# A change to a kernel

A Trainium2 kernel in raw Bass. Each change is traced through the code before it is run; then its result is given, and at the end why.

## The inputs

From the reference program:

~~~python
kernel_name = 'mk_dlrm_tower_d1_rec_r8_4e91fe'
~~~

The reference program's inputs, by name, type and shape:

~~~text
dense_ctx: float32 [512, 16]
ids: int32 [512, 39]
tbl_0: float32 [125000, 16]
tbl_1: float32 [1250, 16]
tbl_2: float32 [1000, 16]
tbl_3: float32 [1000, 16]
tbl_4: float32 [1250, 16]
tbl_5: float32 [12500, 16]
tbl_6: float32 [12500, 16]
tbl_7: float32 [1250, 16]
tbl_8: float32 [1000, 16]
tbl_9: float32 [1250, 16]
tbl_10: float32 [1000, 16]
tbl_11: float32 [1000, 16]
tbl_12: float32 [1000, 16]
tbl_13: float32 [12500, 16]
tbl_14: float32 [12500, 16]
tbl_15: float32 [1000, 16]
tbl_16: float32 [1000, 16]
tbl_17: float32 [1250, 16]
tbl_18: float32 [12500, 16]
tbl_19: float32 [125000, 16]
tbl_20: float32 [1250, 16]
tbl_21: float32 [1250, 16]
tbl_22: float32 [12500, 16]
tbl_23: float32 [12500, 16]
tbl_24: float32 [125000, 16]
tbl_25: float32 [1000, 16]
tbl_26: float32 [1000, 16]
tbl_27: float32 [1250, 16]
tbl_28: float32 [12500, 16]
tbl_29: float32 [125000, 16]
tbl_30: float32 [1250, 16]
tbl_31: float32 [1250, 16]
tbl_32: float32 [12500, 16]
tbl_33: float32 [125000, 16]
tbl_34: float32 [125000, 16]
tbl_35: float32 [12500, 16]
tbl_36: float32 [125000, 16]
tbl_37: float32 [125000, 16]
tbl_38: float32 [1000, 16]
W_top1: float32 [400, 512]
b_top1: float32 [512]
W_top2: float32 [512, 256]
b_top2: float32 [256]
W_top3: float32 [256, 1]
L0_rec_w0: float32 [1521, 128]
L0_rec_w1: float32 [4992, 128]
L0_rec_w2: float32 [4992, 128]
L0_rec_b0: float32 [128]
L0_rec_b1: float32 [128]
L0_rec_b2: float32 [128]
~~~

## The kernel

This version passes the check below.

~~~python
from contextlib import ExitStack
import concourse.bass as bass
from concourse import mybir
ALU = mybir.AluOpType
ACT = mybir.ActivationFunctionType
F32 = mybir.dt.float32
F32R = mybir.dt.float32r
I32 = mybir.dt.int32
AX_X = mybir.AxisListType.X
P = 128
BATCH = 512
FIELDS = 39
EMB = 16
UNITS = 128
LAYERS = 3
TILE_B = 32
TILES = BATCH // TILE_B
N = TILE_B * EMB
GROUP = P // TILE_B
GROUPS = -(-FIELDS // GROUP)
LAST_GROUP = FIELDS - GROUP * (GROUPS - 1)
SHIFTS = FIELDS // 2 + 1
PER_STEP = 3
STEPS0 = -(-SHIFTS // PER_STEP)
SHIFT_OF = [[PER_STEP * k + j + 1 for j in range(PER_STEP)] for k in range(STEPS0 - 1)] + [[SHIFTS - 1, 0]]
WIDE = PER_STEP * FIELDS
NARROW = 2 * FIELDS
XT_ROWS = FIELDS + SHIFTS - 1
def spread(total, chunks):
    return [total * (c + 1) // chunks - total * c // chunks for c in range(chunks)]
CH = 3
CHUNKS = FIELDS // CH
SPLIT_IN = spread(18, CHUNKS) + [0] + spread(18, CHUNKS - 1)
SPLIT = {k: [CH * c + r for c in range(CHUNKS) for r in range(SPLIT_IN[(k - 1) * CHUNKS + c])] for k in (1, 2)}
WHOLE = {k: [m for m in range(FIELDS) if m not in SPLIT[k]] for k in (1, 2)}
ZSLOTS = 3
USLOTS = 4
ZSTEPS = 2 * CHUNKS
UNITS_BEFORE = [sum(SPLIT_IN[:s]) for s in range(ZSTEPS + 1)]
USTEPS = UNITS_BEFORE[-1]
NORMS = LAYERS * TILES
TOP1, TOP2 = 512, 256
DENSE = 16
def build(nc, ids_in, base_in, table, xt, dense_t, w0a, w0b, ws_in, wf_in, b0, b1, b2,
          wt1, bt1, wt2, bt2, wt3, out):
    ctx = ExitStack()
    with ctx:
        def sb(name, shape, dt=F32):
            return ctx.enter_context(nc.sbuf_tensor(name, shape, dt))
        def pb(name):
            return ctx.enter_context(nc.psum_tensor(name, [P, N], F32))
        def sem(name):
            return ctx.enter_context(nc.semaphore(name))
        ids_sb = sb("ids_sb", [P, TILES * GROUPS], I32)
        base_sb = sb("base_sb", [P, GROUPS], I32)
        rows_of = sb("rows_of", [P, GROUPS], I32)
        gathered = sb("gathered", [P, GROUPS, EMB])
        x3 = sb("x3", [WIDE, N])
        xr = sb("xr", [WIDE, STEPS0, N])
        z0 = xr
        xb = sb("xb", [P, FIELDS, N])
        z = sb("z", [P, ZSLOTS, CH, N])
        zh = sb("zh", [P, USLOTS, N], F32R)
        zl = sb("zl", [P, USLOTS, N], F32R)
        w0_sb = sb("w0_sb", [WIDE, STEPS0, UNITS])
        wf = [None] + [sb(f"w{k}f", [P, len(WHOLE[k]), UNITS]) for k in (1, 2)]
        wh = [None] + [sb(f"w{k}h", [P, len(SPLIT[k]), UNITS], F32R) for k in (1, 2)]
        wl = [None] + [sb(f"w{k}l", [P, len(SPLIT[k]), UNITS], F32R) for k in (1, 2)]
        w0m = z[:, :, :, :].rearrange("p a b n -> p (a b n)")[0:WIDE, 0:STEPS0 * UNITS].rearrange(
            "p (k o) -> p k o", k=STEPS0)
        STAGED = {1: CHUNKS - 8, 2: CHUNKS - 4}
        staged = [None] + [
            xb[:, CH * STAGED[k]:CH * (STAGED[k] + 4), :].rearrange("p m n -> p (m n)")[:, 0:len(SPLIT[k]) * UNITS]
            .rearrange("p (m o) -> p m o", o=UNITS) for k in (1, 2)]
        bias = sb("bias", [P, LAYERS])
        ones = sb("ones", [P, P])
        traw = sb("traw", [P, N])
        sq = sb("sq", [P, N])
        ssum, dsum, root, inv, prod, half, rnorm = (
            sb(name, [P, TILE_B]) for name in ("ssum", "dsum", "root", "inv", "prod", "half", "rnorm"))
        feat = sb("feat", [P, LAYERS, BATCH])
        bt1_sb = sb("bt1_sb", [P, TOP1 // P])
        bt2_sb = sb("bt2_sb", [P, TOP2 // P])
        wt3_sb = sb("wt3_sb", [P, TOP2 // P])
        top = xb[:, :, :].rearrange("p m n -> p (m n)")
        wt1_sb = top[:, 0:LAYERS * TOP1].rearrange("p (k o) -> p k o", k=LAYERS)
        wt1d_sb = top[0:DENSE, LAYERS * TOP1:4 * TOP1]
        wt2_sb = top[:, 4 * TOP1:4 * TOP1 + 4 * TOP2].rearrange("p (k o) -> p k o", k=4)
        dense_sb = top[0:DENSE, 4 * TOP1 + 4 * TOP2:4 * TOP1 + 4 * TOP2 + BATCH]
        h1 = z[:, 0:2, :, :].rearrange("p a b n -> p (a b n)")[:, 0:4 * BATCH].rearrange("p (k b) -> p k b", k=4)
        h2 = z[:, 2, 0:2, :]
        y_sb = traw[0:1, :]
        acc = [pb(f"acc{k}") for k in range(LAYERS)]
        t_ps = [pb("t0_ps"), pb("t1_ps")]
        nrm = pb("nrm")
        ids_loaded = sem("ids_loaded")
        rows_ready = sem("rows_ready")
        rows_gathered = sem("rows_gathered")
        xt_written = sem("xt_written")
        w0a_loaded, w0b_loaded = sem("w0a_loaded"), sem("w0b_loaded")
        staged_loaded = [None, sem("staged1_loaded"), sem("staged2_loaded")]
        wf_loaded = sem("wf_loaded")
        wh_ready, wl_ready = sem("wh_ready"), sem("wl_ready")
        small_loaded = sem("small_loaded")
        w0_ready = sem("w0_ready")
        ones_ready = sem("ones_ready")
        x0_loaded = sem("x0_loaded")
        xb_loaded = [sem(f"xb_loaded{c}") for c in range(CHUNKS)]
        z0_ready = sem("z0_ready")
        acc0_ready = sem("acc0_ready")
        z_ready = sem("z_ready")
        whole_used = sem("whole_used")
        zh_ready, zl_ready = sem("zh_ready"), sem("zl_ready")
        unit_used = sem("unit_used")
        raw_ready = sem("raw_ready")
        ssum_ready = sem("ssum_ready")
        nrm_ready = sem("nrm_ready")
        root_ready = sem("root_ready")
        step_done = sem("step_done")
        t_ready = [sem("t0_ready"), sem("t1_ready")]
        feat_ready = sem("feat_ready")
        top_loaded = sem("top_loaded")
        h1_acc, h1_ready = sem("h1_acc"), sem("h1_ready")
        h2_acc, h2_ready = sem("h2_acc"), sem("h2_ready")
        y_acc, y_ready, y_written = sem("y_acc"), sem("y_ready"), sem("y_written")
        def slot_before(i, s):
            if s >= ZSLOTS:
                return i, s - ZSLOTS
            if isinstance(i, int) and i == 0:
                return None
            return i - 1, max(r for r in range(ZSTEPS) if r % ZSLOTS == s)
        def unit_slot_free(i, u):
            if isinstance(i, int) and i == 0 and u < USLOTS:
                return None
            return USTEPS * i + u - USLOTS + 1
        EVAC_AT, SUMS_AT, ADD_AT, ROOT_AT, NORM_AT = 1, 3, 3, 5, 6
        ADD0_AT = 3
        FIND_AT, GATHER_FROM = UNITS_BEFORE[CHUNKS] - 4, UNITS_BEFORE[CHUNKS]
        GATHERS = {GATHER_FROM: range(0, 6)} | {GATHER_FROM + 4 * n: [5 + n] for n in range(1, GROUPS - 5)}
        block = ctx.enter_context(nc.Block())
        @block.gpsimd
        def _(pool):
            nc.gpsimd.memset(ones[:, :], 1.0).then_inc(ones_ready, 1)
            pool.wait_ge(ids_loaded, 32)
            def find_rows(j):
                nc.gpsimd.tensor_tensor(rows_of[:, :], ids_sb[:, bass.ts(j, GROUPS)], base_sb[:, :],
                                        ALU.add).then_inc(rows_ready, 1)
            def gather(g):
                n = P if g < GROUPS - 1 else LAST_GROUP * TILE_B
                nc.gpsimd.indirect_dma_start(
                    gathered[0:n, g, :], None, table[:, :],
                    bass.IndirectOffsetOnAxis(rows_of[0:n, g:g + 1], 0)).then_inc(rows_gathered, 16)
            def tile(i, ahead=True):
                for s in range(ZSTEPS):
                    for r in range(SPLIT_IN[s]):
                        u = UNITS_BEFORE[s] + r
                        if ahead and u == FIND_AT:
                            pool.wait_ge(xt_written, 64 * (i + 2))
                            find_rows(i + 2)
                        if ahead and u == FIND_AT + 1:
                            pool.wait_ge(rows_ready, i + 3)
                        if ahead and u in GATHERS:
                            for g in GATHERS[u]:
                                gather(g)
                        n = unit_slot_free(i, u)
                        if n is not None:
                            pool.wait_ge(unit_used, n)
                        pool.wait_ge(zh_ready, USTEPS * i + u + 1)
                        nc.gpsimd.tensor_tensor(zl[:, u % USLOTS, :], z[:, s % ZSLOTS, r, :],
                                                zh[:, u % USLOTS, :].bitcast(F32),
                                                ALU.subtract).then_inc(zl_ready, 1)
            find_rows(0)
            pool.wait_ge(rows_ready, 1)
            for g in range(GROUPS):
                gather(g)
            pool.wait_ge(rows_gathered, 16 * GROUPS)
            find_rows(1)
            pool.wait_ge(xt_written, 64)
            pool.wait_ge(rows_ready, 2)
            for g in range(GROUPS):
                gather(g)
            tile(0)
            with pool.Fori(1, TILES - 2) as i:
                tile(i)
            with pool.Fori(TILES - 2, TILES) as i:
                tile(i, ahead=False)
        @block.sync
        def _(sp):
            sp.dma_start(ids_sb[:, :], ids_in).then_inc(ids_loaded, 16)
            sp.dma_start(base_sb[:, :], base_in).then_inc(ids_loaded, 16)
            sp.dma_start(w0m[:, :, :], w0b).then_inc(w0b_loaded, 16)
            sp.dma_start(w0_sb[:, :, :], w0a).then_inc(w0a_loaded, 16)
            def write_fields(j):
                sp.wait_ge(rows_gathered, 16 * GROUPS * (j + 1))
                for first, rows in ((0, FIELDS), (FIELDS, SHIFTS - 1)):
                    full, rest = divmod(rows, GROUP)
                    blk = xt[bass.ds(j, 1), first:first + rows, :].rearrange("a m n -> (a m) n")
                    sp.dma_start(blk[0:full * GROUP, :].rearrange("(g f) (b d) -> (f b) g d", f=GROUP, d=EMB),
                                   gathered[:, 0:full, :]).then_inc(xt_written, 16)
                    sp.dma_start(blk[full * GROUP:rows, :].rearrange("f (b d) -> (f b) d", d=EMB),
                                   gathered[0:rest * TILE_B, full, :]).then_inc(xt_written, 16)
            def load_layer0(i):
                sp.wait_ge(xt_written, 64 * (i + 1))
                blk = xt[bass.ds(i, 1), :, :].rearrange("a m n -> (a m) n")
                for j in range(PER_STEP):
                    sp.dma_start(x3[j * FIELDS:(j + 1) * FIELDS, :], blk[0:FIELDS, :]).then_inc(x0_loaded, 16)
                    src = bass.AP(blk.tensor, blk.offset + (j + 1) * N,
                                  [[N, FIELDS], [PER_STEP * N, STEPS0 - 1], [1, N]])
                    sp.dma_start(xr[j * FIELDS:(j + 1) * FIELDS, 0:STEPS0 - 1, :], src).then_inc(x0_loaded, 16)
                for j, s in enumerate(SHIFT_OF[-1]):
                    sp.dma_start(xr[j * FIELDS:(j + 1) * FIELDS, STEPS0 - 1, :],
                                 blk[s:s + FIELDS, :]).then_inc(x0_loaded, 16)
            def load_fields(i):
                later = not (isinstance(i, int) and i == 0)
                for c in range(CHUNKS):
                    if not later and c in STAGED.values():
                        k = 1 if c == STAGED[1] else 2
                        sp.wait_ge(wl_ready, k)
                    if later:
                        sp.wait_ge(z_ready, ZSTEPS * (i - 1) + CHUNKS + c + 1)
                    blk = xt[bass.ds(i, 1), c * CH:(c + 1) * CH, :].rearrange("a m n -> a (m n)")
                    sp.dma_start(xb[:, c * CH:(c + 1) * CH, :].rearrange("p m n -> p (m n)"),
                                 bass.AP(blk.tensor, blk.offset, [[0, P], [1, CH * N]])).then_inc(xb_loaded[c], 16)
            write_fields(0)
            load_layer0(0)
            load_fields(0)
            write_fields(1)
            sp.wait_ge(acc0_ready, 1)
            load_layer0(1)
            with sp.Fori(1, TILES - 1) as i:
                load_fields(i)
                write_fields(i + 1)
                load_layer0(i + 1)
            load_fields(TILES - 1)
            sp.wait_ge(z_ready, ZSTEPS * TILES)
            sp.dma_start(wt1_sb, wt1[0:LAYERS * P, :].rearrange("(k p) o -> p k o", p=P)).then_inc(top_loaded, 16)
            sp.dma_start(wt1d_sb, wt1[LAYERS * P:LAYERS * P + DENSE, :]).then_inc(top_loaded, 16)
            sp.dma_start(dense_sb, dense_t).then_inc(top_loaded, 16)
            sp.dma_start(wt2_sb, wt2.rearrange("(k p) o -> p k o", p=P)).then_inc(top_loaded, 16)
            sp.wait_ge(y_ready, 1)
            sp.dma_start(out.rearrange("b a -> a b"), y_sb).then_inc(y_written, 16)
            sp.wait_ge(y_written, 16)
        @block.scalar
        def _(act):
            for k, b in enumerate((b0, b1, b2)):
                act.dma_start(bias[:, k:k + 1], b.rearrange("(p a) -> p a", a=1)).then_inc(small_loaded, 16)
            for k in (1, 2):
                act.dma_start(staged[k], ws_in[k]).then_inc(staged_loaded[k], 16)
            for k in (1, 2):
                act.dma_start(wf[k][:, :, :], wf_in[k]).then_inc(wf_loaded, 16)
            act.dma_start(bt1_sb[:, :], bt1.rearrange("(k p) -> p k", p=P),
                          allow_slow_non_contiguous=True).then_inc(small_loaded, 16)
            act.dma_start(bt2_sb[:, :], bt2.rearrange("(k p) -> p k", p=P),
                          allow_slow_non_contiguous=True).then_inc(small_loaded, 16)
            act.dma_start(wt3_sb[:, :], wt3.rearrange("(k p) a -> p (k a)", p=P),
                          allow_slow_non_contiguous=True).then_inc(small_loaded, 16)
            act.wait_ge(small_loaded, 6 * 16)
            for k in (1, 2):
                act.wait_ge(staged_loaded[k], 16)
                nc.scalar.copy(wh[k][:, :, :], staged[k]).then_inc(wh_ready, 1)
            def evacuate(k, i, n):
                if k == 0:
                    act.wait_ge(acc0_ready, i + 1)
                else:
                    act.wait_ge(unit_used, USTEPS * i + UNITS_BEFORE[k * CHUNKS])
                if not (isinstance(n, int) and n == 0):
                    act.wait_ge(feat_ready, n)
                nc.scalar.activation(sq[:, :], acc[k][:, :], ACT.Square,
                                     bias=bias[:, k:k + 1]).then_inc(raw_ready, 1)
                nc.scalar.activation(traw[:, :], acc[k][:, :], ACT.Identity,
                                     bias=bias[:, k:k + 1]).then_inc(raw_ready, 1)
            def square_root(n):
                act.wait_ge(nrm_ready, n + 1)
                nc.scalar.activation(root[:, :], nrm[:, 0:TILE_B], ACT.Sqrt).then_inc(root_ready, 1)
            def high_parts(i, s):
                act.wait_ge(z_ready, ZSTEPS * i + s + 1)
                for r in range(SPLIT_IN[s]):
                    u = UNITS_BEFORE[s] + r
                    n = unit_slot_free(i, u)
                    if n is not None:
                        act.wait_ge(unit_used, n)
                    nc.scalar.copy(zh[:, u % USLOTS, :], z[:, s % ZSLOTS, r, :]).then_inc(zh_ready, 1)
            def tile(i, first=False, last=False):
                for s in range(ZSTEPS):
                    if s == EVAC_AT and not first:
                        evacuate(2, i - 1, 3 * i)
                    if s == ROOT_AT and not first:
                        square_root(3 * i)
                    if s == CHUNKS:
                        evacuate(1, i, 3 * i + 1)
                        square_root(3 * i + 1)
                    if s == CHUNKS + EVAC_AT and not last:
                        evacuate(0, i + 1, 3 * i + 2)
                    if s == CHUNKS + ROOT_AT and not last:
                        square_root(3 * i + 2)
                    high_parts(i, s)
            evacuate(0, 0, 0)
            square_root(0)
            tile(0, first=True)
            with act.Fori(1, TILES - 1) as i:
                tile(i)
            tile(TILES - 1, last=True)
            evacuate(2, TILES - 1, NORMS - 1)
            square_root(NORMS - 1)
            for j in range(TOP1 // P):
                act.wait_ge(h1_acc, j + 1)
                nc.scalar.activation(h1[:, j, :], acc[j % 3][:, :], ACT.Relu,
                                     bias=bt1_sb[:, j:j + 1]).then_inc(h1_ready, 1)
            for j in range(TOP2 // P):
                act.wait_ge(h2_acc, j + 1)
                nc.scalar.activation(h2[:, j, :], t_ps[j][:, :], ACT.Relu,
                                     bias=bt2_sb[:, j:j + 1]).then_inc(h2_ready, 1)
            act.wait_ge(y_acc, 1)
            nc.scalar.copy(y_sb, nrm[0:1, :]).then_inc(y_ready, 1)
        @block.vector
        def _(dve):
            def products0(i):
                dve.wait_ge(x0_loaded, 16 * 8 * (i + 1))
                for k in range(STEPS0):
                    n = WIDE if k < STEPS0 - 1 else NARROW
                    nc.vector.tensor_tensor(z0[0:n, k, :], x3[0:n, :], xr[0:n, k, :],
                                            ALU.mult).then_inc(z0_ready, 1)
            def products(i, k, c):
                s = (k - 1) * CHUNKS + c
                if c == 0:
                    dve.wait_ge(t_ready[k - 1], i + 1)
                if k == 1:
                    dve.wait_ge(xb_loaded[c], 16 * (i + 1))
                before = slot_before(i, s)
                if before is not None:
                    j, r = before
                    dve.wait_ge(whole_used, ZSTEPS * j + r + 1)
                    dve.wait_ge(zl_ready, USTEPS * j + UNITS_BEFORE[r + 1])
                nc.vector.tensor_tensor(
                    z[:, s % ZSLOTS, :, :],
                    t_ps[k - 1][:, :].rearrange("p (a n) -> p a n", a=1).broadcast_to([P, CH, N]),
                    xb[:, c * CH:(c + 1) * CH, :], ALU.mult).then_inc(z_ready, 1)
            def sums(n):
                dve.wait_ge(raw_ready, 2 * (n + 1))
                if not (isinstance(n, int) and n == 0):
                    dve.wait_ge(nrm_ready, n)
                nc.vector.tensor_reduce(ssum[:, :], sq[:, :].rearrange("p (b d) -> p b d", d=EMB),
                                        axis=AX_X, op=ALU.add).then_inc(ssum_ready, 1)
            def normalize(k, i, n):
                base = 5 * n
                dve.wait_ge(root_ready, n + 1)
                nc.vector.reciprocal(inv[:, :], root[:, :]).then_inc(step_done, 1)
                dve.wait_ge(step_done, base + 1)
                nc.vector.tensor_tensor(prod[:, :], nrm[:, 0:TILE_B], inv[:, :], ALU.mult).then_inc(step_done, 1)
                dve.wait_ge(step_done, base + 2)
                nc.vector.scalar_tensor_tensor(half[:, :], prod[:, :], -0.5, inv[:, :],
                                               ALU.mult, ALU.mult).then_inc(step_done, 1)
                dve.wait_ge(step_done, base + 3)
                nc.vector.scalar_tensor_tensor(rnorm[:, :], half[:, :], 1.5, inv[:, :],
                                               ALU.add, ALU.mult).then_inc(step_done, 1)
                dve.wait_ge(step_done, base + 4)
                if k < 2:
                    nc.vector.tensor_tensor(
                        t_ps[k][:, :].rearrange("p (b d) -> p b d", d=EMB),
                        traw[:, :].rearrange("p (b d) -> p b d", d=EMB),
                        rnorm[:, :].rearrange("p (b a) -> p b a", a=1).broadcast_to([P, TILE_B, EMB]),
                        ALU.mult).then_inc(t_ready[k], 1)
                nc.vector.tensor_reduce(dsum[:, :], traw[:, :].rearrange("p (b d) -> p b d", d=EMB),
                                        axis=AX_X, op=ALU.add).then_inc(step_done, 1)
                dve.wait_ge(step_done, base + 5)
                nc.vector.tensor_tensor(feat[:, k, bass.ts(i, TILE_B)], dsum[:, :], rnorm[:, :],
                                        ALU.mult).then_inc(feat_ready, 1)
            def tile(i, first=False, last=False):
                for c in range(CHUNKS):
                    if c == SUMS_AT and not first:
                        sums(3 * i)
                    if c == NORM_AT and not first:
                        normalize(2, i - 1, 3 * i)
                    products(i, 1, c)
                if not last:
                    products0(i + 1)
                sums(3 * i + 1)
                normalize(1, i, 3 * i + 1)
                for c in range(CHUNKS):
                    if c == SUMS_AT and not last:
                        sums(3 * i + 2)
                    if c == NORM_AT and not last:
                        normalize(0, i + 1, 3 * i + 2)
                    products(i, 2, c)
            dve.wait_ge(w0a_loaded, 16)
            dve.wait_ge(w0b_loaded, 16)
            nc.vector.tensor_tensor(w0_sb[:, 0:STEPS0 - 1, :], w0_sb[:, 0:STEPS0 - 1, :],
                                    w0m[:, 0:STEPS0 - 1, :], ALU.add).then_inc(w0_ready, 1)
            nc.vector.tensor_tensor(w0_sb[0:FIELDS, STEPS0 - 1, :], w0_sb[0:FIELDS, STEPS0 - 1, :],
                                    w0m[0:FIELDS, STEPS0 - 1, :], ALU.add).then_inc(w0_ready, 1)
            for k in (1, 2):
                dve.wait_ge(wh_ready, k)
                nc.vector.tensor_tensor(wl[k][:, :, :], staged[k], wh[k][:, :, :].bitcast(F32),
                                        ALU.subtract).then_inc(wl_ready, 1)
            products0(0)
            sums(0)
            normalize(0, 0, 0)
            tile(0, first=True)
            with dve.Fori(1, TILES - 1) as i:
                tile(i)
            tile(TILES - 1, last=True)
            sums(NORMS - 1)
            normalize(2, TILES - 1, NORMS - 1)
        @block.tensor
        def _(pe):
            def layer0(i, steps, evacuated=None):
                for k in steps:
                    if k == 0 and evacuated is not None:
                        pe.wait_ge(raw_ready, evacuated)
                    n = WIDE if k < STEPS0 - 1 else NARROW
                    pe.wait_ge(z0_ready, STEPS0 * i + k + 1)
                    last = nc.tensor.matmul(acc[0][:, :], w0_sb[0:n, k, :], z0[0:n, k, :],
                                            start=(k == 0), stop=(k == STEPS0 - 1))
                if steps[-1] == STEPS0 - 1:
                    last.then_inc(acc0_ready, 1)
            def layer(i, k, chunks, evacuated=None):
                for c in chunks:
                    if c == 0 and evacuated is not None:
                        pe.wait_ge(raw_ready, evacuated)
                    s = (k - 1) * CHUNKS + c
                    pe.wait_ge(z_ready, ZSTEPS * i + s + 1)
                    for r in range(SPLIT_IN[s], CH):
                        last = nc.tensor.matmul(acc[k][:, :], wf[k][:, WHOLE[k].index(CH * c + r), :],
                                                z[:, s % ZSLOTS, r, :], start=(c == 0 and r == SPLIT_IN[s]), stop=False)
                    last.then_inc(whole_used, 1)
                    for r in range(SPLIT_IN[s]):
                        u = UNITS_BEFORE[s] + r
                        w, q = SPLIT[k].index(CH * c + r), u % USLOTS
                        pe.wait_ge(zl_ready, USTEPS * i + u + 1)
                        nc.tensor.matmul(acc[k][:, :], wh[k][:, w, :], zl[:, q, :], start=False, stop=False)
                        nc.tensor.matmul(acc[k][:, :], wl[k][:, w, :], zh[:, q, :], start=False, stop=False)
                        nc.tensor.matmul(acc[k][:, :], wh[k][:, w, :], zh[:, q, :], start=False,
                                         stop=(w == len(SPLIT[k]) - 1)).then_inc(unit_used, 1)
            def add_partitions(n):
                pe.wait_ge(ssum_ready, n + 1)
                if not (isinstance(n, int) and n == 0):
                    pe.wait_ge(feat_ready, n)
                nc.tensor.matmul(nrm[:, 0:TILE_B], ones[:, :], ssum[:, :],
                                 start=True, stop=True).then_inc(nrm_ready, 1)
            def tile(i, first=False, last=False):
                layer(i, 1, range(0, ADD_AT), None if first else 2 * (3 * i - 1))
                if not first:
                    add_partitions(3 * i)
                layer(i, 1, range(ADD_AT, CHUNKS))
                if not last:
                    layer0(i + 1, range(0, ADD0_AT), 2 if first else 2 * (3 * i))
                add_partitions(3 * i + 1)
                if not last:
                    layer0(i + 1, range(ADD0_AT, STEPS0))
                layer(i, 2, range(0, ADD_AT), None if first else 2 * (3 * i + 1))
                if not last:
                    add_partitions(3 * i + 2)
                layer(i, 2, range(ADD_AT, CHUNKS))
            pe.wait_ge(w0_ready, 2)
            pe.wait_ge(ones_ready, 1)
            layer0(0, range(STEPS0))
            add_partitions(0)
            pe.wait_ge(wf_loaded, 32)
            pe.wait_ge(wl_ready, 2)
            tile(0, first=True)
            with pe.Fori(1, TILES - 1) as i:
                tile(i)
            tile(TILES - 1, last=True)
            add_partitions(NORMS - 1)
            pe.wait_ge(top_loaded, 64)
            pe.wait_ge(small_loaded, 6 * 16)
            pe.wait_ge(feat_ready, NORMS)
            for j in range(TOP1 // P):
                if j == 3:
                    pe.wait_ge(h1_ready, 1)
                o = slice(j * P, (j + 1) * P)
                for k in range(LAYERS):
                    nc.tensor.matmul(acc[j % 3][:, :], wt1_sb[:, k, o], feat[:, k, :], start=(k == 0), stop=False)
                nc.tensor.matmul(acc[j % 3][:, :], wt1d_sb[:, o], dense_sb[:, :],
                                 start=False, stop=True).then_inc(h1_acc, 1)
            for j in range(TOP2 // P):
                for k in range(TOP1 // P):
                    pe.wait_ge(h1_ready, k + 1)
                    last = nc.tensor.matmul(t_ps[j][:, :], wt2_sb[:, k, j * P:(j + 1) * P], h1[:, k, :],
                                            start=(k == 0), stop=(k == TOP1 // P - 1))
                last.then_inc(h2_acc, 1)
            for k in range(TOP2 // P):
                pe.wait_ge(h2_ready, k + 1)
                last = nc.tensor.matmul(nrm[0:1, :], wt3_sb[:, k:k + 1], h2[:, k, :],
                                        start=(k == 0), stop=(k == TOP2 // P - 1))
            last.then_inc(y_acc, 1)
def kernel(**inputs):
    import numpy as np
    import concourse.bacc as bacc
    from concourse import mybir as mb
    from concourse.bass_utils import run_bass_kernel_spmd as run
    a = {name: np.ascontiguousarray(v) for name, v in inputs.items()}
    tables = [a[f"tbl_{f}"] for f in range(FIELDS)]
    vocab = [t.shape[0] for t in tables]
    starts = np.concatenate([[0], np.cumsum(vocab)])[:FIELDS]
    ids = np.zeros((BATCH, GROUPS * GROUP), np.int32)
    ids[:, :FIELDS] = a["ids"]
    ids = ids.reshape(TILES, TILE_B, GROUPS, GROUP).transpose(3, 1, 0, 2).reshape(P, TILES * GROUPS)
    base = np.zeros(GROUPS * GROUP, np.int32)
    base[:FIELDS] = starts
    base = np.repeat(base.reshape(GROUPS, GROUP).T, TILE_B, axis=0)
    w0 = a["L0_rec_w0"].reshape(FIELDS, FIELDS, UNITS)
    w0a, w0b = (np.zeros((WIDE, STEPS0, UNITS), np.float32) for _ in range(2))
    h = np.arange(FIELDS)
    for k, shifts in enumerate(SHIFT_OF):
        for j, s in enumerate(shifts):
            w0a[j * FIELDS:(j + 1) * FIELDS, k] = w0[h, (h + s) % FIELDS]
            w0b[j * FIELDS:(j + 1) * FIELDS, k] = w0[(h + s) % FIELDS, h]
    w12 = {k: a[f"L0_rec_w{k}"].reshape(FIELDS, UNITS, UNITS).transpose(1, 0, 2) for k in (1, 2)}
    ws, wf = ({k: np.ascontiguousarray(w12[k][:, fields[k]]) for k in (1, 2)} for fields in (SPLIT, WHOLE))
    ins = {
        "ids": np.ascontiguousarray(ids), "base": np.ascontiguousarray(base), "table": np.concatenate(tables),
        "dense_t": np.ascontiguousarray(a["dense_ctx"].T), "w0a": w0a, "w0b": w0b,
        "w1s": ws[1], "w2s": ws[2], "w1f": wf[1], "w2f": wf[2], "b0": a["L0_rec_b0"], "b1": a["L0_rec_b1"],
        "b2": a["L0_rec_b2"], "wt1": a["W_top1"], "bt1": a["b_top1"], "wt2": a["W_top2"], "bt2": a["b_top2"],
        "wt3": a["W_top3"],
    }
    nc = bacc.Bacc("TRN2", target_bir_lowering=False, num_devices=1)
    t = {n: nc.dram_tensor(f"in_{n}", v.shape, mb.dt.from_np(v.dtype), kind="ExternalInput").ap()
         for n, v in ins.items()}
    xt = nc.dram_tensor("xt", [TILES, XT_ROWS, N], mb.dt.float32, kind="Internal").ap()
    out = nc.dram_tensor("out_y", [BATCH, 1], mb.dt.float32, kind="ExternalOutput").ap()
    build(nc, t["ids"], t["base"], t["table"], xt, t["dense_t"], t["w0a"], t["w0b"],
          {1: t["w1s"], 2: t["w2s"]}, {1: t["w1f"], 2: t["w2f"]},
          t["b0"], t["b1"], t["b2"], t["wt1"], t["bt1"], t["wt2"], t["bt2"], t["wt3"], out)
    r = run(nc, [{f"in_{n}": v for n, v in ins.items()}], core_ids=[0])
    return r.results[0]["out_y"]
~~~

## The check

Each version is built for the chip and then run in the instruction-level simulator with its race detector on. The run must end, and the outputs must be finite and agree with the reference within bounds. A version can fail by a data race, a semaphore race, a deadlock, NaN or inf, wrong values, a read of memory that it has not written, or a refusal by the build. The simulator fills memory that was never written with NaN and refuses most reads of bytes that still belong to an earlier tile.

## Change 1, to the kernel above

~~~diff
--- before.py
+++ after.py
@@ -30,7 +30,7 @@
     return [total * (c + 1) // chunks - total * c // chunks for c in range(chunks)]
 CH = 3
 CHUNKS = FIELDS // CH
-SPLIT_IN = spread(18, CHUNKS) + [0] + spread(18, CHUNKS - 1)
+SPLIT_IN = spread(20, CHUNKS) + [0] + spread(16, CHUNKS - 1)
 SPLIT = {k: [CH * c + r for c in range(CHUNKS) for r in range(SPLIT_IN[(k - 1) * CHUNKS + c])] for k in (1, 2)}
 WHOLE = {k: [m for m in range(FIELDS) if m not in SPLIT[k]] for k in (1, 2)}
 ZSLOTS = 3
@@ -134,9 +134,9 @@
                 return None
             return USTEPS * i + u - USLOTS + 1
         EVAC_AT, SUMS_AT, ADD_AT, ROOT_AT, NORM_AT = 1, 3, 3, 5, 6
-        ADD0_AT = 3
+        ADD0_AT = 2
         FIND_AT, GATHER_FROM = UNITS_BEFORE[CHUNKS] - 4, UNITS_BEFORE[CHUNKS]
-        GATHERS = {GATHER_FROM: range(0, 6)} | {GATHER_FROM + 4 * n: [5 + n] for n in range(1, GROUPS - 5)}
+        GATHERS = {GATHER_FROM: range(GROUPS)}
         block = ctx.enter_context(nc.Block())
         @block.gpsimd
         def _(pool):
@@ -223,6 +223,8 @@
                                  bass.AP(blk.tensor, blk.offset, [[0, P], [1, CH * N]])).then_inc(xb_loaded[c], 16)
             write_fields(0)
             load_layer0(0)
+            for k in (1, 2):
+                sp.dma_start(wf[k][:, :, :], wf_in[k]).then_inc(wf_loaded, 16)
             load_fields(0)
             write_fields(1)
             sp.wait_ge(acc0_ready, 1)
@@ -246,8 +248,6 @@
                 act.dma_start(bias[:, k:k + 1], b.rearrange("(p a) -> p a", a=1)).then_inc(small_loaded, 16)
             for k in (1, 2):
                 act.dma_start(staged[k], ws_in[k]).then_inc(staged_loaded[k], 16)
-            for k in (1, 2):
-                act.dma_start(wf[k][:, :, :], wf_in[k]).then_inc(wf_loaded, 16)
             act.dma_start(bt1_sb[:, :], bt1.rearrange("(k p) -> p k", p=P),
                           allow_slow_non_contiguous=True).then_inc(small_loaded, 16)
             act.dma_start(bt2_sb[:, :], bt2.rearrange("(k p) -> p k", p=P),
@@ -336,7 +336,7 @@
                     t_ps[k - 1][:, :].rearrange("p (a n) -> p a n", a=1).broadcast_to([P, CH, N]),
                     xb[:, c * CH:(c + 1) * CH, :], ALU.mult).then_inc(z_ready, 1)
             def sums(n):
-                dve.wait_ge(raw_ready, 2 * (n + 1))
+                dve.wait_ge(raw_ready, 2 * n + 1)
                 if not (isinstance(n, int) and n == 0):
                     dve.wait_ge(nrm_ready, n)
                 nc.vector.tensor_reduce(ssum[:, :], sq[:, :].rearrange("p (b d) -> p b d", d=EMB),
@@ -354,15 +354,17 @@
                 nc.vector.scalar_tensor_tensor(rnorm[:, :], half[:, :], 1.5, inv[:, :],
                                                ALU.add, ALU.mult).then_inc(step_done, 1)
                 dve.wait_ge(step_done, base + 4)
+                dve.wait_ge(raw_ready, 2 * (n + 1))
                 if k < 2:
                     nc.vector.tensor_tensor(
                         t_ps[k][:, :].rearrange("p (b d) -> p b d", d=EMB),
                         traw[:, :].rearrange("p (b d) -> p b d", d=EMB),
                         rnorm[:, :].rearrange("p (b a) -> p b a", a=1).broadcast_to([P, TILE_B, EMB]),
                         ALU.mult).then_inc(t_ready[k], 1)
+            def features(k, i, n):
                 nc.vector.tensor_reduce(dsum[:, :], traw[:, :].rearrange("p (b d) -> p b d", d=EMB),
                                         axis=AX_X, op=ALU.add).then_inc(step_done, 1)
-                dve.wait_ge(step_done, base + 5)
+                dve.wait_ge(step_done, 5 * (n + 1))
                 nc.vector.tensor_tensor(feat[:, k, bass.ts(i, TILE_B)], dsum[:, :], rnorm[:, :],
                                         ALU.mult).then_inc(feat_ready, 1)
             def tile(i, first=False, last=False):
@@ -371,6 +373,7 @@
                         sums(3 * i)
                     if c == NORM_AT and not first:
                         normalize(2, i - 1, 3 * i)
+                        features(2, i - 1, 3 * i)
                     products(i, 1, c)
                 if not last:
                     products0(i + 1)
@@ -381,7 +384,10 @@
                         sums(3 * i + 2)
                     if c == NORM_AT and not last:
                         normalize(0, i + 1, 3 * i + 2)
+                        features(0, i + 1, 3 * i + 2)
                     products(i, 2, c)
+                    if c == 0:
+                        features(1, i, 3 * i + 1)
             dve.wait_ge(w0a_loaded, 16)
             dve.wait_ge(w0b_loaded, 16)
             nc.vector.tensor_tensor(w0_sb[:, 0:STEPS0 - 1, :], w0_sb[:, 0:STEPS0 - 1, :],
@@ -395,12 +401,14 @@
             products0(0)
             sums(0)
             normalize(0, 0, 0)
+            features(0, 0, 0)
             tile(0, first=True)
             with dve.Fori(1, TILES - 1) as i:
                 tile(i)
             tile(TILES - 1, last=True)
             sums(NORMS - 1)
             normalize(2, TILES - 1, NORMS - 1)
+            features(2, TILES - 1, NORMS - 1)
         @block.tensor
         def _(pe):
             def layer0(i, steps, evacuated=None):
~~~

### Trace

1. Diff by hunk.
   - `SPLIT_IN`: 18/18 units becomes 20/16. This touches `SPLIT`, `WHOLE`, `wf`/`wh`/`wl`, `staged`, and every count on `zh_ready`, `zl_ready` and `unit_used`.
   - `ADD0_AT` 3 to 2: `add_partitions(3i+1)` sits earlier among the `layer0(i+1)` matmuls.
   - `GATHERS`: all gathers at one unit. Touches `gathered`, `rows_of`, `rows_gathered`.
   - The `wf` loads move from the scalar queue to sync (`wf_loaded`).
   - `sums` waits `raw_ready` 2n+1. `normalize` gains a wait for 2(n+1).
   - `features` is split off: `traw`, `dsum`, `rnorm`, `feat`, `step_done`, `feat_ready`. For k=1 it runs after `products(i, 2, 0)`.

2. Counts. `spread(20,13)` has running sums 0,1,3,4,6,7,9,10,12,13,15,16,18,20, so each chunk has 1 or 2. Chunk 13 has 0. `spread(16,12)` gives 1,1,2 repeated. The total `USTEPS` is 36 as before, and 36 % 4 = 0, so `u % USLOTS` stays continuous across tiles. `UNITS_BEFORE[13]`=20 and `[26]`=36. `WHOLE` has 19 and 23 fields, `SPLIT` 20 and 16. Sums 42 and 36 equal the old 21+21 and 18+18, so SBUF is unchanged.

3. Do the accumulation flags survive? Layer 1 starts at c=0, r=1 (`SPLIT_IN[0]`=1), the first matmul issued. Layer 2 starts at s=13, r=0. Every chunk has a whole field because the maximum split is 2, so `last` is always fresh. Stop falls on w=19 and w=15, both in chunk 12, whose split is 2. `evacuate(1)` waits `unit_used` 36i+20, whose last increment is the final layer-1 matmul. `evacuate(2)` waits 36i+36, likewise final.

4. Staging in `xb`. `staged[1]` takes 20*128=2560 of the 6144 floats from chunk 5, and `staged[2]` takes 2048 from chunk 9. `load_fields(0)` waits `wl_ready` k at c=5 and c=9. Chunk 6, where staged[1] spills over, is issued after c=5's wait. The host's `ws`/`wf` arrays are cut from the same `SPLIT`/`WHOLE`, so shapes match.

5. Gathers. `FIND_AT`=16, `GATHER_FROM`=20, `GROUPS`=10. At u=16 pool waits `xt_written` 64(i+2), so tile i+1's rows have left `gathered`. Those stores came after `rows_gathered` 160(i+2), so the old gathers have finished reading `rows_of`. At u=17 it waits `rows_ready` i+3. Then u=20 (s=14) issues g=0..9 into free slots. All ten are issued once, so `rows_gathered` rises by 160 a tile. The prologue already issues ten in a row, and the count per tile is the same. Could increments of tile i+2 satisfy `write_fields(i+1)`'s wait early? No: those gathers come after stores that followed that wait.

6. Does the pool wait at u=16 close a cycle? `products(i,2,1)` is s=14, previous slot 11, and needs `zl_ready` 36i+18, beyond u=16. Pool needs `write_fields(i+1)`, which sync issues after `load_fields(i)`, whose last wait is `z_ready` 26i, all from tile i-1. Its gathers were issued in tile i-1 at u=20. For i=0, `write_fields(1)` needs 320, from the prologue. No cycle.

7. Weight loads on sync. They follow `load_layer0(0)`, which waits `xt_written` 64, fed by pool's first gathers. PE waits `wf_loaded` 32, the full total of both DMAs, before `tile(0)`. The Trainium skill's DMA page says only the full count means the data has landed, and 32 is that count. Nothing on the route to `xt_written` 64 needs PE. `wf` aliases nothing. The scalar queue's later `small_loaded` total is still 6*16.

8. `sums` at 2n+1. `evacuate` writes `sq` first (2n+1), then `traw` (2n+2), on one in-order engine. Only `sq` is read in `sums`. Does PE lean on the dropped half to protect `acc`? `layer(i,1)` waits 2(3i-1), `layer0(i+1)` waits 6i, and `layer(i,2)` waits 2(3i+1): each is the full count of the evacuation of that bank. After `ssum_ready`, PE writes only `nrm` early, a different bank from `acc`. Before reading `traw`, `normalize` waits `raw_ready` 2(n+1), also for k=2 where `features` reads it.

9. Deferred `features(1, i, 3i+1)`. Between it and `normalize` stands only `products(i,2,0)`, which writes `z` and leaves `rnorm`, `dsum`, `traw` alone. `rnorm` was waited with `step_done` base+4. After the reduce, `step_done` is 5n+5 and the wait 5*(n+1) is the same number. `traw` is next overwritten by `evacuate(0, i+1, 3i+2)`, which waits `feat_ready` 3i+2, the increment of this very call. `nrm` is next written by `add_partitions(3i+2)`, with the same wait. The next `step_done` waits begin at 5(3i+2)+1, after it. n order is 3i, 3i+1, 3i+2 in every tile.

10. Can that delay deadlock? `products(i,2,0)` needs `t_ready[1]` i+1, already issued, `whole_used` 26i+11, and `zl_ready` 36i+`UNITS_BEFORE[11]`=16. Those are units 0..15. Act made their high parts by s=10, before its block at s=14. PE has passed layer 1. Act at s=14 waits `acc0_ready` i+2: PE needs `z0_ready` 7(i+2), from `products0(i+1)` earlier on dve, and `add_partitions(3i+1)`, needing `ssum_ready` 3i+2 and `feat_ready` 3i+1, both earlier. Then `products(i,2,1)` and `(i,2,2)` need zl 18 and 20, whose high parts act made by s=12. `sums(3i+2)` at c=3 waits the Square that act issues at s=14. It closes.

11. Slots in z. For i≥1, s=0,1,2 wait on r=24,25,23 of the former tile with `UNITS_BEFORE` 34,36,33. PE reads only whole fields from `z`, covered by `whole_used`; pool's zl covers split fields and, through `zh_ready`, act's read.

12. `ADD0_AT`=2. Matmul steps 0,1, then `nrm`, then 2..6. `steps[-1]` is 1 in the first part, so no increment; the second part increments once. The groups lie in different banks, so start in `nrm` clears nothing of `acc[0]`.

13. Last tile. `features(1,15,46)` runs after `products(15,2,0)`. `evacuate(2,15,47)` waits `feat_ready` 47, which that gives. The final `features(2,15,47)` takes it to 48=`NORMS`, which PE awaits. Step values end at 240. The first tile: `features(0,0,0)` gives `feat_ready` 1, which `add_partitions(1)` and `evacuate(1,0,1)` need.

14. Weighing. No fault was found. The riskiest new access is the late read of `traw` and `rnorm` in `features(1,...)`; `act.wait_ge(feat_ready, n)` in `evacuate` closes it, while `dve.wait_ge(raw_ready, 2 * (n + 1))` closes the early `sums`. The forecast is that the version passes.

Verdict before the run: it passes the check (chance of passing: 93 in 100).

### Result

The version passed the check.

## Why change 1 passed

A near version deadlocked:

~~~text
DeadlockException: Deadlock detected!
simulate(): machine quiescent with 18 timeline(s) still parked — deadlock:
  core 0 I-1212: parked on SemWait { wait: SyncWait { sync_type: semaphore, id: 134, ant_name: Some("unit_used"), wait_mode: sem_ge_reg, wait_value: None, wait_reg: Some("Activation_tmp_1209") }, receive_overhead_ns: 4 }
  core 0 I-1792: parked on SemWait { wait: SyncWait { sync_type: semaphore, id: 114, ant_name: Some("x0_loaded"), wait_mode: sem_ge_reg, wait_value: None, wait_reg: Some("DVE_tmp_1789") }, receive_overhead_ns: 7 }
[cut]
~~~

From that version to this one (the hunks that bear on the fault; 9 others are left out):

~~~diff
--- before.py
+++ after.py
@@ -135,7 +135,7 @@
             return USTEPS * i + u - USLOTS + 1
         EVAC_AT, SUMS_AT, ADD_AT, ROOT_AT, NORM_AT = 1, 3, 3, 5, 6
-        ADD0_AT = 3
+        ADD0_AT = 2
         FIND_AT, GATHER_FROM = UNITS_BEFORE[CHUNKS] - 4, UNITS_BEFORE[CHUNKS]
-        GATHERS = {GATHER_FROM: range(0, 6)} | {GATHER_FROM + 4 * n: [5 + n] for n in range(1, GROUPS - 5)}
+        GATHERS = {GATHER_FROM: range(GROUPS)}
         block = ctx.enter_context(nc.Block())
         @block.gpsimd
~~~

The count most easily broken was that of the gathers. The new split makes `GATHER_FROM` = `UNITS_BEFORE[CHUNKS]` = 20, while units still run 0 to 35. `GATHERS = {GATHER_FROM: range(GROUPS)}` puts all ten at unit 20, so each tile that gathers ahead adds 160 to `rows_gathered`.

The near version kept the spaced form, with keys 20, 24, 28, 32 and 36. Unit 36 never comes, so `gather(9)` is never issued in a tile. With the old split the last key was 18 + 16 = 34, which is reached.

After `tile(0)` the count is 160 + 160 + 144 = 464, and `write_fields(2)` waits for 480. `load_layer0(2)` never follows, so `products0(2)` parks on `x0_loaded` for 384, as I-1792 shows. Pool waits at unit 16 of tile 1 for `xt_written` 192, so units stop at 52. The scalar engine then likely parks as I-1212 in `evacuate(1, 1, 4)`, which needs `unit_used` 56. The message prints no register values, so these waits are worked out from the code.

The deciding rule is the code's own: every gather key must lie below `USTEPS`.

On a chip. No chip run of this version is shown, and a pass in the simulator leaves that open.

The trace in hindsight. The forecast was right. Step 5 decided it: `GATHER_FROM`=20 is reached, ten gathers are issued once, and `rows_gathered` rises by 160 a tile. It did not point out that the old spacing would have placed the last gather at unit 36, so the reason this hunk is necessary went unnamed; step 14 ranked the late `traw` read higher. The pass settles, for the simulator, the doubts about a cycle in steps 6 and 10 and about the deferred `features` in step 9.

To carry over. When a split of units between phases changes, recompute every schedule key derived from it, and check that the last key is still below the loop's unit count, so that each tile issues as many gathers as its waits expect.
